# A change to a kernel

A Trainium2 kernel in Tile. Each change is traced through the code before it is run; then its result is given, and at the end why.

## The inputs

The reference program's inputs, by name, type and shape:

~~~text
x: float32 [4, 192, 128, 128]
L0_conv_w_qkv: float32 [768, 192, 1, 1]
L0_conv_w_dw: float32 [768, 1, 3, 3]
L0_conv_w_proj: float32 [192, 192, 1, 1]
L0_conv_w_fc1: float32 [12, 192, 1, 1]
L0_conv_b_fc1: float32 [12]
L0_conv_w_fc2: float32 [192, 12, 1, 1]
L0_conv_b_fc2: float32 [192]
L0_conv_temperature: float32 [8, 1, 1]
L1_conv_pos_w: float32 [192, 1, 3, 3]
L1_conv_pos_b: float32 [192]
L1_conv_qkv_w: float32 [576, 192]
L1_conv_proj_w: float32 [192, 192]
~~~

## The kernel

This version passes the check below. Parts that the changes do not touch are left out, as marked.

~~~python
from contextlib import ExitStack
import concourse.bass as bass
import concourse.tile as tile
from concourse import mybir
from concourse._compat import with_exitstack
F32 = mybir.dt.float32
BF16 = mybir.dt.bfloat16
AF = mybir.ActivationFunctionType
ALU = mybir.AluOpType
AX = mybir.AxisListType
B, C, H, W = 4, 192, 128, 128
HEADS0 = 8
CH0 = C // HEADS0
RED = 12
NPX = H * W
HALF = 96
G = 64
NG = 3
RB = 4
# ... lines 20 to 25 stand in the diff
GT = NT * 4
QR = 28
def segments(row, n=RB):
    out, done = [], 0
    while done < n:
        slot = (row + done) % RING
        length = min(n - done, RING - slot)
        out.append((slot, length, done))
        done += length
    return out
def dwconv_taps(nc, out, ring, w, row, start):
    slot = row % RING
    start(out, ring[:, slot : slot + RB, 1 : W + 1])
    for t in range(NT):
        if t == 4:
            continue
        dy, dx = t // 3 - 1, t % 3
        for slot, n, o in segments(row + dy):
            nc.vector.scalar_tensor_tensor(
                out[:, o : o + n, :],
                ring[:, slot : slot + n, dx : dx + W],
                w[:, t : t + 1],
                out[:, o : o + n, :],
                ALU.mult,
                ALU.add,
            )
def rows3(t):
    return t.rearrange("p (r w) -> p r w", w=W)
@with_exitstack
def channel_attention_then_dilated_attention(ctx: ExitStack, tc: tile.TileContext, d, out: bass.AP):
    nc = tc.nc
    x = d["x"]
    const = ctx.enter_context(tc.tile_pool(name="const", bufs=1))
    dram = ctx.enter_context(tc.tile_pool(name="dram", bufs=1, space=bass.MemoryType.DRAM))
    def load(pool, name):
# ... lines 61 to 78 stand in the diff
        wts = ctx.enter_context(tc.tile_pool(name="p1w", bufs=1))
        rings = ctx.enter_context(tc.tile_pool(name="p1r", bufs=1))
        xs_p = ctx.enter_context(tc.tile_pool(name="p1x", bufs=4))
        u_p = ctx.enter_context(tc.tile_pool(name="p1u", bufs=4))
        v_p = ctx.enter_context(tc.tile_pool(name="p1v", bufs=6))
        junk_p = ctx.enter_context(tc.tile_pool(name="p1j", bufs=2))
        st = ctx.enter_context(tc.tile_pool(name="p1s", bufs=2))
        ps_u = ctx.enter_context(tc.tile_pool(name="p1pu", bufs=6, space=bass.MemoryType.PSUM))
        ps_g = ctx.enter_context(tc.tile_pool(name="p1pg", bufs=2, space=bass.MemoryType.PSUM))
        wx, wx2, dwv = load(wts, "wx"), load(wts, "wx2"), load(wts, "dwv")
        wl, wl2, dwl = load(wts, "wl"), load(wts, "wl2"), load(wts, "dwl")
        wprojI, wprojT = load(wts, "eye"), load(wts, "wprojT")
        fc1T, bfc1, fc2T, bfc2 = (load(wts, n) for n in ("fc1T", "bfc1", "fc2T", "bfc2"))
        nc.vector.tensor_add(wprojI, wprojI, wprojT)
        ring = rings.tile([128, 3, RING, W + 2], F32, tag="ring", name="ring")
        nc.gpsimd.memset(ring, 0.0)
        for p in range(B // 2):
            im0 = 2 * p
            xsum = st.tile([128, 3, NB], F32, tag="xsum", name=f"xsum{p}")
            xcol = st.tile([128, 3, 2, H], F32, tag="xcol", name=f"xcol{p}")
            xrow = st.tile([128, 3, 3], F32, tag="xrow", name=f"xrow{p}")
            nc.gpsimd.memset(xrow, 0.0)
            if p:
                nc.gpsimd.memset(ring[:, :, RING - 1, :], 0.0)
            for i in range(NB + 1):
                if i < NB:
                    rows = slice(i * RB, (i + 1) * RB)
                    xt = xs_p.tile([128, 3, PX], F32, tag="xt", name=f"xt{p}_{i}")
                    nc.sync.dma_start(
                        xt[:, 0:2, :], x[im0 : im0 + 2, 0:128, rows, :].rearrange("b c h w -> c b (h w)")
                    )
                    for im in range(2):
                        nc.sync.dma_start(
                            xt[im * G : (im + 1) * G, 2, :], x[im0 + im, 128:C, rows, :].rearrange("c h w -> c (h w)")
                        )
                    slot = i * RB % RING
                    us = [u_p.tile([128, 3, PX], F32, tag="us", name=f"us{p}_{i}_{im}") for im in range(2)]
                    for mt in range(3):
                        cols = slice(mt * 128, (mt + 1) * 128)
                        pus = [ps_u.tile([128, PX], F32, tag="pu", name=f"pu{p}_{i}_{mt}_{im}") for im in range(2)]
                        for im in range(2):
                            nc.tensor.matmul(pus[im], wx[:, cols], xt[:, im, :], start=True, stop=False)
                        for im in range(2):
                            half = slice(im * G, (im + 1) * G)
                            nc.tensor.matmul(pus[im], wx2[half, cols], xt[half, 2, :], start=False, stop=True)
                        for im in range(2):
                            nc.scalar.copy(us[im][:, mt, :], pus[im])
                    for im in range(2):
# ... lines 127 to 132 left out
                    for im in range(2):
                        half = slice(im * G, (im + 1) * G)
# ... lines 135 to 137 left out
                    for im in range(2):
                        half = slice(im * G, (im + 1) * G)
                        nc.tensor.matmul(pus[2][half], wx[:, 2 * C + 128 :], xt[:, im, :], start=True, stop=False)
                    for im in range(2):
                        half = slice(im * G, (im + 1) * G)
# ... lines 143 to 163 left out
                for k in range(3):
                    dwconv_taps(
# ... lines 166 to 170 left out
                        lambda o, a, k=k: nc.scalar.activation(o, a, AF.Copy, scale=dwv[:, k, 4:5]),
                    )
                rows = slice(j * RB, (j + 1) * RB)
                nc.sync.dma_start(
                    v_dram[im0 : im0 + 2, 0:128, rows, :].rearrange("b c h w -> c b (h w)"), vts[:, 0:2, :]
                )
                for im in range(2):
                    nc.sync.dma_start(
                        v_dram[im0 + im, 128:C, rows, :].rearrange("c h w -> c (h w)"), vts[im * G : (im + 1) * G, 2, :]
                    )
            gate_bias(nc, st, ps_g, p, xsum, xcol, xrow, wl, wl2, dwl, fc1T, bfc1, fc2T, bfc2, wprojI, biases[p])
def gate_bias(nc, st, ps_g, p, xsum, xcol, xrow, wl, wl2, dwl, fc1T, bfc1, fc2T, bfc2, wprojI, bias):
    small = lambda shape, name: st.tile(shape, F32, tag=name, name=f"{name}{p}")
    tot = small([128, 3], "tot")
    nc.vector.reduce_sum(tot, xsum, axis=AX.X)
    col = small([128, 3, 2], "col")
    nc.vector.reduce_sum(col, xcol, axis=AX.X)
    reach = small([128, 3, 3, 3], "reach")
    cut = small([128, 3, 3, 2], "cut")
    nc.vector.tensor_sub(reach[:, :, :, 1], tot.unsqueeze(2).to_broadcast([128, 3, 3]), xrow)
    for e, c in enumerate((1, 0)):
        nc.vector.tensor_copy(cut[:, :, :, e], col[:, :, c : c + 1].to_broadcast([128, 3, 3]))
        nc.vector.tensor_sub(cut[:, :, 0, e], cut[:, :, 0, e], xcol[:, :, c, H - 1])
# ... lines 194 to 196 left out
    lt = small([HALF, 2, 2, NT], "lt")
    for im in range(2):
        half = slice(im * G, (im + 1) * G)
        pl = ps_g.tile([HALF, 2, NT], F32, tag="pg", name=f"pl{p}_{im}")
        for m in range(2):
            cols = slice(m * HALF, (m + 1) * HALF)
            nc.tensor.matmul(pl[:, m, :], wl[:, cols], taps(reach[:, im]), start=True, stop=False)
            nc.tensor.matmul(pl[:, m, :], wl2[half, cols], taps(reach[half, 2]), start=False, stop=True)
        nc.vector.tensor_mul(lt[:, :, im, :], pl, dwl)
    pool = small([HALF, 2, 2], "pool")
    nc.vector.reduce_sum(pool, lt, axis=AX.X)
    nc.vector.tensor_scalar_mul(pool, pool, 1.0 / NPX)
    pf = ps_g.tile([RED, 2], F32, tag="pg", name=f"pf{p}")
    for s in range(2):
        nc.tensor.matmul(pf, fc1T[:, s, :], pool[:, s, :], start=s == 0, stop=s == 1)
    hid = small([RED, 2], "hid")
    nc.vector.tensor_scalar(hid, pf, bfc1, 0.0, ALU.add, ALU.max)
    pf2 = ps_g.tile([HALF, 2, 2], F32, tag="pg", name=f"pf2{p}")
    for m in range(2):
        nc.tensor.matmul(pf2[:, m, :], fc2T[:, m * HALF : (m + 1) * HALF], hid, start=True, stop=True)
    gate, sig = small([HALF, 2, 2], "gate"), small([HALF, 2, 2], "sig")
    nc.vector.tensor_add(gate, pf2, bfc2.unsqueeze(2).to_broadcast([HALF, 2, 2]))
    nc.scalar.activation(sig, gate, AF.Sigmoid)
# ... lines 220 to 241 stand in the diff
        fin = ctx.enter_context(tc.tile_pool(name="paf", bufs=1))
        ps_c = ctx.enter_context(tc.tile_pool(name="papc", bufs=4, space=bass.MemoryType.PSUM))
        ps_g = ctx.enter_context(tc.tile_pool(name="papg", bufs=2, space=bass.MemoryType.PSUM))
        ps_s = ctx.enter_context(tc.tile_pool(name="paps", bufs=2, space=bass.MemoryType.PSUM))
        same, fold, ones = load(wts, "same"), load(wts, "fold"), load(wts, "ones")
        wph, tempr = load(wts, "wph"), load(wts, "temp")
        logits = fin.tile([CH0, B, HEADS0, CH0], F32, tag="logits", name="logits")
        nq = fin.tile([CH0, B, HEADS0], F32, tag="nq", name="nq")
        nk = fin.tile([CH0, B, HEADS0, CH0], F32, tag="nk", name="nk")
        def convolved(hd, which, pool):
            c0 = which * C + hd * CH0
            full = pool.tile([128, B, W, CH0], F32, tag="conv", name=f"conv{which}_{hd}")
            stats = st.tile([128, B, CH0, 6], F32, tag=f"stats{which}", name=f"stats{which}_{hd}")
            for c4 in range(0, CH0, 4):
                band = band_p.tile([128, 4, 3, 128], F32, tag="band", name=f"band{which}_{hd}_{c4}")
                nc.sync.dma_start(band, d["bands"][:, c0 + c4 : c0 + c4 + 4])
                u = u_p.tile([128, 4, B, W], F32, tag="u", name=f"u{which}_{hd}_{c4}")
                for b in range(B):
                    nc.sync.dma_start(
                        u[:, :, b, :], qk_dram[b, c0 + c4 : c0 + c4 + 4].rearrange("c h w -> h c w")
                    )
                for c in range(4):
                    pc = ps_c.tile([128, B, W], F32, tag="pc", name=f"pc{which}_{hd}_{c4}_{c}")
                    nc.tensor.matmul(pc, band[:, c, 1, :], u[:, c], start=True, stop=False)
                    nc.tensor.matmul(
                        pc[:, :, 1:W], band[:, c, 0, :], u[:, c, :, 0 : W - 1], start=False, stop=False
                    )
                    nc.tensor.matmul(
                        pc[:, :, 0 : W - 1], band[:, c, 2, :], u[:, c, :, 1:W], start=False, stop=True
                    )
                    nc.scalar.copy(full[:, :, :, c4 + c], pc)
                    for b in range(B):
                        nc.vector.bn_stats(stats[:, b, c4 + c, :], pc[:, b, :])
            flat = stats.rearrange("p b c s -> p (b c) s")
            sq = st.tile([128, B, CH0], F32, tag=f"sq{which}", name=f"sq{which}_{hd}")
# ... lines 277 to 279 left out
            nc.vector.tensor_scalar_mul(sqf, sqf, float(W // 2))
# ... lines 281 to 283 left out
        def products(hd, q, sq, k, sk):
            gram = ps_g.tile([HALF, B, HALF], F32, tag="gram", name=f"gram{hd}")
            for b in range(B):
                for w in range(0, W, 4):
                    four = lambda a: a[:, b, w : w + 4, :].rearrange("p w c -> p (w c)")
                    nc.tensor.matmul(gram[:, b, :], four(q), four(k), start=w == 0, stop=w + 4 == W)
            kept = st.tile([HALF, B, CH0, 4], F32, tag="kept", name=f"kept{hd}")
            nc.vector.tensor_mul(
                kept,
                gram.rearrange("p b (w c) -> p b c w", w=4),
                same.unsqueeze(1).unsqueeze(1).to_broadcast([HALF, B, CH0, 4]),
            )
            part = st.tile([HALF, B * CH0], F32, tag="part", name=f"part{hd}")
            nc.vector.reduce_sum(part, kept.rearrange("p b c w -> p (b c) w"), axis=AX.X)
            sm = ps_s.tile([CH0, 2 * B * CH0 + B], F32, tag="sm", name=f"sm{hd}")
            nc.tensor.matmul(sm[:, : B * CH0], fold, part, start=True, stop=True)
            nc.tensor.matmul(
                sm[:, B * CH0 : 2 * B * CH0], ones[:, :CH0], sk.rearrange("p b c -> p (b c)"), start=True, stop=True
            )
            for b in range(B):
                nc.tensor.matmul(
                    sm[:, 2 * B * CH0 + b : 2 * B * CH0 + b + 1], sq[:, b, :], ones[:, :1], start=True, stop=True
                )
            by_image = lambda a: a.rearrange("p (b c) -> p b c", b=B)
            nc.vector.tensor_copy(logits[:, :, hd, :], by_image(sm[:, : B * CH0]))
            nc.vector.tensor_copy(nk[:, :, hd, :], by_image(sm[:, B * CH0 : 2 * B * CH0]))
            nc.vector.tensor_copy(nq[:, :, hd], sm[:, 2 * B * CH0 :])
# ... lines 311 to 314 left out
        for n in (nq, nk):
            flat = n.rearrange("p b h -> p (b h)") if n is nq else n.rearrange("p b h c -> p (b h c)")
            nc.scalar.activation(flat, flat, AF.Sqrt)
            nc.vector.tensor_scalar_max(flat, flat, 1e-12)
            nc.vector.reciprocal(flat, flat)
        nc.vector.tensor_mul(nq, nq, tempr.unsqueeze(1).to_broadcast([CH0, B, HEADS0]))
        nh = B * HEADS0
        rows = logits.rearrange("p b h c -> p (b h) c")
        wide = lambda a: a.unsqueeze(2).to_broadcast([CH0, nh, CH0])
        nc.vector.tensor_mul(rows, rows, nk.rearrange("p b h c -> p (b h) c"))
        nc.vector.tensor_mul(rows, rows, wide(nq.rearrange("p b h -> p (b h)")))
        top, tot = fin.tile([CH0, nh], F32, tag="top", name="top"), fin.tile([CH0, nh], F32, tag="tot", name="tot")
        nc.vector.tensor_reduce(top, rows, AX.X, ALU.max)
        nc.vector.tensor_sub(rows, rows, wide(top))
        nc.scalar.activation(rows, rows, AF.Exp)
        nc.vector.reduce_sum(tot, rows, axis=AX.X)
        nc.vector.reciprocal(tot, tot)
        nc.vector.tensor_mul(rows, rows, wide(tot))
        for b in range(B):
            mixed = fin.tile([CH0, HEADS0, C], F32, tag="mixed", bufs=2, name=f"mixed{b}")
            for hd in range(0, HEADS0, 2):
                pm = ps_c.tile([128, B, W], F32, tag="pc", name=f"pm{b}_{hd}")
                two = pm.rearrange("p b w -> p (b w)")[:CH0, : 2 * C].rearrange("p (h o) -> p h o", h=2)
                for e in range(2):
# ... lines 339 to 551 stand in the diff
    eye = np.eye(C, dtype=f).reshape(2, HALF, C).transpose(1, 0, 2)
    pick = np.zeros((128, QR + 32), f)
    pick[np.arange(128), QR + np.arange(128) // HD1] = 1
    order = np.zeros((128, NS), f)
    for col in range(NS):
        order[col // 4 % 4 * 32 + col // 16 * 4 + col % 4, col] = 1
    spread = np.zeros((3, NT, 4, NT, 4, HD1), f)
    for t in range(NT):
        for h in range(4):
            spread[:, t, h, t, h] = 1
    import ml_dtypes
    bf = ml_dtypes.bfloat16
    return {
        "same": np.repeat(np.eye(4, dtype=f), CH0, axis=0),
        "fold": np.tile(np.eye(CH0, dtype=f), (4, 1)),
        "ones": np.ones((128, CH0), f),
        "eye": eye,
        "pick": pick,
        "order": order,
        "spread": spread.reshape(NS, NT, 128).astype(bf),
        "ident16": np.eye(128, dtype=f).astype(bf),
    }
def _laid_out(inputs):
    import numpy as np
    a = {k: np.asarray(v) for k, v in inputs.items()}
    wq = a["L0_conv_w_qkv"][:, :, 0, 0]
    dw = a["L0_conv_w_dw"][:, 0].reshape(4 * C, NT)
    wproj = a["L0_conv_w_proj"][:, :, 0, 0]
    w1 = a["L1_conv_qkv_w"]
    def halves(w):
        return w.reshape(2, HALF, -1).transpose(1, 0, 2)
# ... lines 583 to 595 stand in the diff
        return np.stack([w[:128], w[:128], rest(w)], axis=1)
    bands = np.zeros((H, 2 * C, 3, H), dw.dtype)
    taps = dw[: 2 * C].reshape(2 * C, 3, 3)
    for dy in range(3):
        o = np.arange(max(0, 1 - dy), min(H, H + 1 - dy))
        bands[o + dy - 1, :, :, o] = taps[:, dy, :]
    wx = wq[: 3 * C].T
    out = {
        "x": a["x"],
        "wx": wx[:128],
        "wx2": rest(wx),
        "bands": bands,
        "wl": wq[3 * C :].T[:128],
        "wl2": rest(wq[3 * C :].T),
        "dwl": halves(dw[3 * C :]),
        "wprojT": halves(wproj.T),
        "fc1T": halves(a["L0_conv_w_fc1"][:, :, 0, 0].T),
        "bfc1": a["L0_conv_b_fc1"].reshape(RED, 1),
        "fc2T": a["L0_conv_w_fc2"][:, :, 0, 0].T,
        "bfc2": a["L0_conv_b_fc2"].reshape(2, HALF).T,
# ... lines 616 to 626 stand in the diff
def build(arrays):
    import concourse.bacc as bacc
    nc = bacc.Bacc("TRN2", target_bir_lowering=False, num_devices=1)
    d = {
        n: nc.dram_tensor(f"in_{n}", a.shape, mybir.dt.from_np(a.dtype), kind="ExternalInput").ap()
        for n, a in arrays.items()
    }
    out = nc.dram_tensor("out_0", (B, C, H, W), F32, kind="ExternalOutput").ap()
    with tile.TileContext(nc) as tc:
        channel_attention_then_dilated_attention(tc, d, out)
    return nc
def kernel(**inputs):
    from concourse.bass_utils import run_bass_kernel_spmd
    arrays = _laid_out(inputs)
    nc = build(arrays)
    r = run_bass_kernel_spmd(nc, [{f"in_{n}": v for n, v in arrays.items()}], core_ids=[0])
    return r.results[0]["out_0"]
~~~

## The check

Each version is built for the chip and then run in the instruction-level simulator with its race detector on. The run must end, and the outputs must be finite and agree with the reference within bounds. A version can fail by a data race, a semaphore race, a deadlock, NaN or inf, wrong values, a read of memory that it has not written, or a refusal by the build. The simulator fills memory that was never written with NaN and refuses most reads of bytes that still belong to an earlier tile. Tile gives a tile its slot at its first write; tiles of one tag take their slots in the order in which the code first writes them, while other ready work may be reordered; a deadlock over slots is found when the kernel is built.

## Change 1, to the kernel above

~~~diff
--- before.py
+++ after.py
@@ -20,6 +20,7 @@
 NB = H // RB
 PX = RB * W
 RING = 12
+RING_K, RING_V = 16, 20
 NT = 9
 HD1 = 32
 NS = NG * NT * 4
@@ -61,18 +62,20 @@
         t = pool.tile(list(d[name].shape), d[name].dtype, tag=name, name=name)
         nc.sync.dma_start(t, d[name])
         return t
-    mixes, biases = [], []
+    wp1 = load(const, "wp1")
+    mix1, mix2, biases = [], [], []
+    for b in range(B):
+        mix1.append(const.tile([128, C], F32, tag=f"mix1{b}", name=f"mix1{b}"))
+        mix2.append(const.tile([128, C], F32, tag=f"mix2{b}", name=f"mix2{b}"))
+        nc.sync.dma_start(mix2[b][0:G], d["wp2"])
     for p in range(B // 2):
-        mix = const.tile([128, NG, NG, 128], F32, tag=f"mix{p}", name=f"mix{p}")
-        nc.gpsimd.memset(mix, 0.0)
-        mixes.append(mix)
         biases.append(const.tile([128, NG], F32, tag=f"bias{p}", name=f"bias{p}"))
     qk_dram = dram.tile([B, 2 * C, H, W], F32, tag="qk_dram", name="qk_dram")
     v_dram = dram.tile([B, C, H, W], F32, tag="v_dram", name="v_dram")
     mix_dram = dram.tile([B, C, C], F32, tag="mix_dram", name="mix_dram")
     project(tc, d, x, load, qk_dram, v_dram, biases)
-    channel_attention(tc, d, load, qk_dram, mix_dram, mixes)
-    second_pass(tc, d, x, load, mixes, biases, v_dram, out)
+    channel_attention(tc, d, load, qk_dram, mix_dram, mix1, mix2)
+    second_pass(tc, d, x, load, wp1, mix1, mix2, biases, v_dram, out)
 def project(tc, d, x, load, qk_dram, v_dram, biases):
     nc = tc.nc
     with ExitStack() as ctx:
@@ -220,22 +223,17 @@
     nc.vector.tensor_mul(gate, gate, sig)
     pb = ps_g.tile([128, NG], F32, tag="pg", name=f"pb{p}")
     for im in range(2):
-        for m in range(NG):
+        half = slice(im * G, (im + 1) * G)
+        for to, cols in ((pb[:, im : im + 1], slice(0, 128)), (pb[half, 2:3], slice(128, C))):
             for s in range(2):
-                nc.tensor.matmul(
-                    pb[im * G : (im + 1) * G, m : m + 1],
-                    wprojI[:, s, m * G : (m + 1) * G],
-                    gate[:, s, im : im + 1],
-                    start=s == 0,
-                    stop=s == 1,
-                )
+                nc.tensor.matmul(to, wprojI[:, s, cols], gate[:, s, im : im + 1], start=s == 0, stop=s == 1)
     nc.vector.tensor_copy(bias, pb)
-def channel_attention(tc, d, load, qk_dram, mix_dram, mixes):
+def channel_attention(tc, d, load, qk_dram, mix_dram, mix1, mix2):
     nc = tc.nc
     with ExitStack() as ctx:
         wts = ctx.enter_context(tc.tile_pool(name="paw", bufs=1))
         band_p = ctx.enter_context(tc.tile_pool(name="pab", bufs=4))
-        u_p = ctx.enter_context(tc.tile_pool(name="pau", bufs=4))
+        u_p = ctx.enter_context(tc.tile_pool(name="pau", bufs=3))
         q_p = ctx.enter_context(tc.tile_pool(name="paq", bufs=1))
         k_p = ctx.enter_context(tc.tile_pool(name="pak", bufs=1))
         st = ctx.enter_context(tc.tile_pool(name="pas", bufs=2))
@@ -339,213 +337,286 @@
                     nc.tensor.matmul(two[:, e, :], logits[:, b, hd + e, :], wph[:, hd + e, :], start=True, stop=True)
                 nc.vector.tensor_copy(mixed[:, hd : hd + 2, :], two)
             nc.sync.dma_start(mix_dram[b].rearrange("(h c) o -> c h o", c=CH0), mixed)
-            p0 = (b % 2) * G
-            for k in range(NG):
-                nc.sync.dma_start(
-                    mixes[b // 2][p0 : p0 + G, k, :, p0 : p0 + G],
-                    mix_dram[b, k * G : (k + 1) * G, :].rearrange("c (m o) -> c m o", o=G),
-                )
-def second_pass(tc, d, x, load, mixes, biases, v_dram, out):
+            nc.sync.dma_start(mix1[b], mix_dram[b, 0:128, :])
+            nc.sync.dma_start(mix2[b][G:128], mix_dram[b, 128:C, :])
+def second_pass(tc, d, x, load, wp1, mix1, mix2, biases, v_dram, out):
     nc = tc.nc
     with ExitStack() as ctx:
-        wts = ctx.enter_context(tc.tile_pool(name="p2w", bufs=1))
-        rings = ctx.enter_context(tc.tile_pool(name="p2r", bufs=1))
-        xp = ctx.enter_context(tc.tile_pool(name="p2x", bufs=3))
-        w4 = ctx.enter_context(tc.tile_pool(name="p2a", bufs=4))
-        w3 = ctx.enter_context(tc.tile_pool(name="p2b", bufs=3))
-        w2 = ctx.enter_context(tc.tile_pool(name="p2c", bufs=2))
-        w1 = ctx.enter_context(tc.tile_pool(name="p2d", bufs=1))
-        ps_c = ctx.enter_context(tc.tile_pool(name="p2pc", bufs=2, space=bass.MemoryType.PSUM))
-        ps_e = ctx.enter_context(tc.tile_pool(name="p2pe", bufs=3, space=bass.MemoryType.PSUM))
-        ps_s = ctx.enter_context(tc.tile_pool(name="p2ps", bufs=1, space=bass.MemoryType.PSUM))
-        wp, wqkv, wo = (load(wts, n) for n in ("wp", "wqkv", "wo"))
-        posw, posb = (load(wts, n) for n in ("posw", "posb"))
+        pool = lambda name, bufs, **kw: ctx.enter_context(tc.tile_pool(name=name, bufs=bufs, **kw))
+        wts, rings = pool("p2w", 1), pool("p2r", 1)
+        in_p, y_p, w5, w4, w3, w2, w1 = (
+            pool(f"p2{c}", n) for c, n in (("x", 2), ("y", 4), ("a", 5), ("b", 4), ("c", 3), ("d", 2), ("e", 1))
+        )
+        psum = lambda name, bufs: pool(name, bufs, space=bass.MemoryType.PSUM)
+        ps_c, ps_e, ps_q, ps_y, ps_s, ps_t = (
+            psum(f"p2p{c}", n) for c, n in (("c", 2), ("e", 2), ("q", 1), ("y", 1), ("s", 1), ("t", 1))
+        )
+        wq1, wq2, wo, posw, posb = (load(wts, n) for n in ("wq1", "wq2", "wo", "posw", "posb"))
         pick, order, spread, ident16 = (load(wts, n) for n in ("pick", "order", "spread", "ident16"))
         nc.vector.tensor_scalar_add(posw[:, :, 4], posw[:, :, 4], 1.0)
-        hring = rings.tile([128, NG, RING, W + 2], F32, tag="hring", name="hring")
-        kring = rings.tile([128, NG, RING, W + 6], F32, tag="kring", name="kring")
-        vring = rings.tile([128, NG, RING, W + 6], F32, tag="vring", name="vring")
+        hring = rings.tile([128, 3, RING, W + 2], F32, tag="hring", name="hring")
+        kring = rings.tile([128, NG, RING_K, W + 6], F32, tag="kring", name="kring")
+        vring = rings.tile([128, NG, RING_V, W + 6], F32, tag="vring", name="vring")
         nc.gpsimd.memset(hring, 0.0)
-        def mm3(ps, w, m, rhs, start=True, stop=True):
-            for k in range(NG):
-                nc.tensor.matmul(ps, w[:, k, m, :], rhs[k], start=start and k == 0, stop=stop and k == NG - 1)
-        for p in range(B // 2):
-            mix, bias = mixes[p], biases[p]
-            qs = {}
-            if p:
-                nc.gpsimd.memset(hring[:, :, RING - 1, :], 0.0)
-            def layer0(i):
-                xt = xp.tile([128, NG, PX], F32, tag="xt", name=f"x{p}_{i}")
-                vt = xp.tile([128, NG, PX], F32, tag="vt", name=f"v{p}_{i}")
-                for t, of in ((xt, x), (vt, v_dram)):
-                    for im in range(2):
-                        nc.sync.dma_start(
-                            t[im * G : (im + 1) * G],
-                            of[2 * p + im, :, i * RB : (i + 1) * RB, :].rearrange("(g c) h w -> c g (h w)", c=G),
-                        )
-                xt, vs = ([t[:, k, :] for k in range(NG)] for t in (xt, vt))
-                slot = i * RB % RING
-                for m in range(NG):
-                    pc = ps_c.tile([128, PX], F32, tag="pc", name=f"ph{p}_{i}_{m}")
-                    mm3(pc, wp, m, xt, stop=False)
-                    mm3(pc, mix, m, vs, start=False)
+        mm = nc.tensor.matmul
+        work, tiles = [], {}
+        halves2 = [slice(0, G), slice(G, 128)]
+        def at(t, f, *args):
+            work.append((t, len(work), f, args))
+        def runs(n, dy, size, reflect):
+            p, i = divmod(n, NB)
+            out = []
+            for o in range(RB):
+                r = i * RB + o + dy
+                if not 0 <= r < H:
+                    if not reflect:
+                        continue
+                    r = -r if r < 0 else 2 * (H - 1) - r
+                slot = (p * H + r) % size
+                if out and out[-1][0] + out[-1][1] == slot and out[-1][2] + out[-1][1] == o:
+                    out[-1][1] += 1
+                else:
+                    out.append([slot, 1, o])
+            return out
+        def loads(n):
+            p, i = divmod(n, NB)
+            rows = slice(i * RB, (i + 1) * RB)
+            t = tiles["in", n] = in_p.tile([128, 6, PX], F32, tag="in", name=f"in{n}")
+            for e, of in enumerate((x, v_dram)):
+                of = of[2 * p : 2 * p + 2, :, rows, :]
+                nc.sync.dma_start(t[:, 2 * e : 2 * e + 2, :], of[:, 0:128].rearrange("b c h w -> c b (h w)"))
+                nc.sync.dma_start(t[halves2[e], 4:6, :], of[:, 128:C].rearrange("b c h w -> c b (h w)"))
+        def plan_h(n):
+            p, i = divmod(n, NB)
+            slot = n * RB % RING
+            def product(m, j):
+                if j == 0:
+                    tiles["ph", n, m] = ps_c.tile([128, PX], F32, tag="pc", name=f"ph{n}_{m}")
+                ps, t = tiles["ph", n, m], tiles["in", n]
+                for im in range(2):
+                    if m < 2 and m != im:
+                        continue
+                    w = (wp1, mix1[2 * p + im], mix2[2 * p + im])[j]
+                    to, cols = (ps, slice(0, 128)) if m < 2 else (ps[halves2[im]], slice(128, C))
+                    mm(to, w[:, cols], t[:, 2 * j + im, :], start=j == 0, stop=j == 2)
+                if j == 2:
                     nc.scalar.activation(
-                        hring[:, m, slot : slot + RB, 1 : W + 1], rows3(pc), AF.Identity, bias=bias[:, m : m + 1]
-                    )
-                if i == NB - 1:
-                    nc.gpsimd.memset(hring[:, :, H % RING, :], 0.0)
-            def position(i):
-                ys = []
+                        hring[:, m, slot : slot + RB, 1 : W + 1],
+                        rows3(tiles.pop(("ph", n, m))),
+                        AF.Identity,
+                        bias=biases[p][:, m : m + 1],
+                    )
+            for m in range(3):
+                for j in range(3):
+                    at(n + 0.6 + 0.4 * (3 * m + j) / 9, product, m, j)
+        def plan_conv(n):
+            slot = n * RB % RING
+            def centre(k):
+                if k == 0:
+                    tiles["y", n] = y_p.tile([128, 3, PX], F32, tag="y", name=f"y{n}")
+                acc = tiles["pa", n, k] = ps_y.tile([128, PX], F32, tag="pa", name=f"pa{n}_{k}")
+                nc.scalar.activation(
+                    rows3(acc),
+                    hring[:, k, slot : slot + RB, 1 : W + 1],
+                    AF.Identity,
+                    bias=posb[:, k : k + 1],
+                    scale=posw[:, k, 4:5],
+                )
+            def tap(k, t, last):
+                acc = rows3(tiles["pa", n, k])
+                to = rows3(tiles["y", n][:, k, :]) if last else acc
+                for slot, length, o in runs(n, t // 3 - 1, RING, False):
+                    nc.vector.scalar_tensor_tensor(
+                        to[:, o : o + length, :],
+                        hring[:, k, slot : slot + length, t % 3 : t % 3 + W],
+                        posw[:, k, t : t + 1],
+                        acc[:, o : o + length, :],
+                        ALU.mult,
+                        ALU.add,
+                    )
+            for k in range(3):
+                at(n + 2 + (8 * k + 0.2) / 24, centre, k)
+                for j, t in enumerate((0, 1, 2, 6, 7, 8, 3, 5)):
+                    at(n + 2 + (8 * k + j + 0.9) / 24, tap, k, t, j == 7)
+        def project(to, n, col, j):
+            y = tiles["y", n]
+            for im in range(2):
+                half = halves2[im]
+                if j == 0:
+                    mm(to[half], wq1[:, col : col + G], y[:, im, :], start=True, stop=False)
+                else:
+                    mm(to[half], wq2[half, col : col + G], y[half, 2, :], start=False, stop=True)
+        def plan_kv(n):
+            def product(which, g, j):
+                if j == 0:
+                    tiles["pkv", n, which, g] = ps_c.tile([128, PX], F32, tag="pc", name=f"pkv{n}_{which}_{g}")
+                ps = tiles["pkv", n, which, g]
+                project(ps, n, which * C + g * G, j)
+                if j == 0:
+                    return
+                del tiles["pkv", n, which, g]
+                ring, size = (kring, RING_K) if which == 1 else (vring, RING_V)
+                slot, pad = n * RB % size, g + 1
+                rows = ring[:, g, slot : slot + RB, :]
+                nc.scalar.copy(rows[:, :, 3 : 3 + W], rows3(ps))
+                nc.gpsimd.tensor_copy(rows[:, :, 3 - pad : 3], rows[:, :, 3 + pad : 3 : -1])
+                nc.gpsimd.tensor_copy(rows[:, :, 3 + W : 3 + W + pad], rows[:, :, W + 1 : W + 1 - pad : -1])
+            for which in (1, 2):
                 for g in range(NG):
-                    y = w4.tile([128, PX], F32, tag="y", name=f"y{p}_{i}_{g}")
-                    dwconv_taps(
-                        nc,
-                        rows3(y),
-                        hring[:, g],
-                        posw[:, g, :],
-                        i * RB,
-                        lambda o, a, g=g: nc.scalar.activation(
-                            o, a, AF.Identity, bias=posb[:, g : g + 1], scale=posw[:, g, 4:5]
-                        ),
-                    )
-                    ys.append(y)
-                return ys
-            def qkv(i, ys):
-                slot = i * RB % RING
-                q = w2.tile([128, NG, PX], F32, tag="q", name=f"q{p}_{i}")
-                qs[i] = q
+                    for j in range(2):
+                        at(n + 3 + 0.6 * (6 * (which - 1) + 2 * g + j) / 12, product, which, g, j)
+        def windows(ring, size, n, g, t):
+            dil = g + 1
+            dy, dx = (t // 3 - 1) * dil, (t % 3 - 1) * dil
+            for slot, length, o in runs(n, dy, size, True):
+                yield ring[:, g, slot : slot + length, 3 + dx : 3 + dx + W], slice(o * W, (o + length) * W)
+        def plan_scores(n):
+            t0 = n + 4.65
+            def query(g):
+                q = tiles["q", n, g] = ps_q.tile([128, PX], F32, tag="q", name=f"q{n}_{g}")
+                for j in range(2):
+                    project(q, n, g * G, j)
+            def prod(g, t):
+                q = tiles["q", n, g]
+                to = tiles["prod", n, g, t] = w3.tile([128, PX], F32, tag="prod", name=f"prod{n}_{g}_{t}")
+                for win, px in windows(kring, RING_K, n, g, t):
+                    nc.vector.tensor_mul(rows3(to[:, px]), rows3(q[:, px]), win)
+            def pick_sums(g, t):
+                k = g * NT + t
+                row, quad = divmod(k, 4)
+                if k == 0:
+                    tiles["sc", n] = ps_s.tile([128, PX], F32, tag="sc", name=f"sc{n}")
+                mm(
+                    tiles["sc", n][quad * 32 : (quad + 1) * 32, :],
+                    pick[:, QR - 4 * row : QR - 4 * row + 32],
+                    tiles.pop(("prod", n, g, t)),
+                    start=row == 0,
+                    stop=k + 4 >= NG * NT,
+                )
+            for g in range(NG):
+                at(t0 + (NT * g + 0.1) / 27, query, g)
+                for t in range(NT):
+                    at(t0 + (NT * g + t + 0.5) / 27, prod, g, t)
+                    at(t0 + (NT * g + t + 2.0) / 27, pick_sums, g, t)
+        def plan_softmax(n):
+            t0 = n + 5.65
+            nh = RB * NG
+            by_tap = lambda a: a.rearrange("p r (g t f) -> p (r g) t f", t=NT, f=4)
+            over = lambda a: a.rearrange("p r (g t f) -> p (r g) f t", t=NT, f=4)
+            wide = lambda a: a.unsqueeze(2).to_broadcast([128, nh, NT, 4])
+            whole = lambda a: a.rearrange("p r (g c) -> p (r g) c", c=GT)
+            part = lambda s: tiles["parts", n][:, :, :, s, :].rearrange("p r g c -> p (r g) c")
+            def reorder():
+                s_sb = w1.tile([128, PX], F32, tag="s_sb", name=f"s{n}")
+                nc.scalar.copy(s_sb, tiles.pop(("sc", n)))
+                st = tiles["st", n] = ps_t.tile([128, RB, NS], F32, tag="st", name=f"st{n}")
+                for r in range(RB):
+                    mm(st[:, r, :], s_sb[:, r * W : (r + 1) * W], order, start=True, stop=True)
+            def top():
+                mx = tiles["mx", n] = w2.tile([128, nh, 4], F32, tag="mx", name=f"mx{n}")
+                nc.vector.tensor_reduce(mx, over(tiles["st", n]), AX.X, ALU.max)
+            def below():
+                e = tiles["e", n] = w2.tile([128, RB, NS], F32, tag="e", name=f"e{n}")
+                nc.vector.tensor_sub(by_tap(e), by_tap(tiles.pop(("st", n))), wide(tiles.pop(("mx", n))))
+                nc.scalar.activation(e, e, AF.Exp, scale=HD1**-0.5)
+            def total():
+                sm = tiles["sm", n] = w2.tile([128, nh, 4], F32, tag="sm", name=f"sm{n}")
+                nc.vector.reduce_sum(sm, over(tiles["e", n]), axis=AX.X)
+                nc.vector.reciprocal(sm, sm)
+            def divide():
+                e = tiles["e", n]
+                nc.gpsimd.tensor_mul(by_tap(e), by_tap(e), wide(tiles.pop(("sm", n))))
+            def part0():
+                tiles["parts", n] = w2.tile([128, RB, NG, 3, GT], BF16, tag="parts", name=f"parts{n}")
+                nc.scalar.copy(part(0), whole(tiles["e", n]))
+            def rest():
+                e = whole(tiles["e", n])
+                nc.gpsimd.tensor_sub(e, e, part(0))
+            def part1():
+                nc.scalar.copy(part(1), whole(tiles["e", n]))
+            def part2():
+                nc.gpsimd.tensor_sub(part(2), whole(tiles.pop(("e", n))), part(1))
+            def transposed(g):
+                parts = tiles["parts", n]
+                pe = ps_t.tile([128, RB, NS], F32, tag="st", name=f"pe{n}_{g}").bitcast(BF16)
+                pe = pe.rearrange("p r c -> p (r c)")[:NS, :PX]
+                for r in range(RB):
+                    nc.tensor.transpose(
+                        pe[:, r * W : (r + 1) * W], parts[:, r, g].rearrange("p s c -> p (s c)"), ident16
+                    )
+                e_sb = tiles["e_sb", n, g] = w2.tile([NS, PX], BF16, tag=f"e_sb{g}", name=f"e_sb{n}_{g}")
+                nc.scalar.copy(e_sb, pe)
+            for t, f in (
+                (0.045, reorder),
+                (0.07, top),
+                (0.09, below),
+                (0.14, total),
+                (0.16, divide),
+                (0.19, part0),
+                (0.21, rest),
+                (0.24, part1),
+                (0.26, part2),
+            ):
+                at(t0 + t, f)
+            for g in range(NG):
+                at(t0 + 0.31 + 0.04 * g, transposed, g)
+        def plan_mixed(n):
+            p, i = divmod(n, NB)
+            t0 = n + 6.1
+            def expand(g, t):
+                ex = tiles["ex", n, g, t] = ps_e.tile([128, PX], F32, tag="ex", name=f"ex{n}_{g}_{t}")
+                mm(ex, spread[:, t, :], tiles["e_sb", n, g], start=True, stop=True)
+            def term(g, t):
+                ex = tiles.pop(("ex", n, g, t))
+                if t == 0:
+                    to = tiles["acc", n, g] = w5.tile([128, PX], F32, tag="acc", name=f"acc{n}_{g}")
+                else:
+                    to = w4.tile([128, PX], F32, tag="term", name=f"term{n}_{g}_{t}")
+                for win, px in windows(vring, RING_V, n, g, t):
+                    nc.vector.tensor_mul(rows3(to[:, px]), rows3(ex[:, px]), win)
+                if t:
+                    acc = tiles["acc", n, g]
+                    nc.gpsimd.tensor_add(acc, acc, to)
+            def outputs(m, g):
+                if m == 0 and g == 0:
+                    tiles["o", n] = w2.tile([128, 3, PX], F32, tag="o", name=f"o{n}")
+                if g == 0:
+                    tiles["po", n, m] = [
+                        ps_c.tile([128, PX], F32, tag="pc", name=f"po{n}_{m}_{e}") for e in range(2 - m)
+                    ]
+                ps, acc, o = tiles["po", n, m], tiles["acc", n, g], tiles["o", n]
+                for im in range(2):
+                    half = halves2[im]
+                    to, cols = (ps[0][half], slice(128, C)) if m else (ps[im], slice(0, 128))
+                    mm(to, wo[half, g, cols], acc[half], start=g == 0, stop=g == NG - 1)
+                if g < NG - 1:
+                    return
+                rows = slice(i * RB, (i + 1) * RB)
+                for e in range(2 - m):
+                    nc.scalar.copy(o[:, 2 * m + e, :], ps[e])
+                if m == 0:
+                    nc.sync.dma_start(
+                        out[2 * p : 2 * p + 2, 0:128, rows, :].rearrange("b c h w -> c b (h w)"), o[:, 0:2, :]
+                    )
+                    return
+                for im in range(2):
+                    nc.sync.dma_start(
+                        out[2 * p + im, 128:C, rows, :].rearrange("c h w -> c (h w)"), o[halves2[im], 2, :]
+                    )
+            for g in range(NG):
+                for t in range(NT):
+                    at(t0 + (NT * g + t - 0.6) / 27, expand, g, t)
+                    at(t0 + (NT * g + t + 0.7) / 27, term, g, t)
+            for m in range(2):
                 for g in range(NG):
-                    pad = g + 1
-                    for which, ring in ((0, None), (1, kring), (2, vring)):
-                        pc = ps_c.tile([128, PX], F32, tag="pc", name=f"pq{p}_{i}_{g}_{which}")
-                        mm3(pc, wqkv, which * NG + g, ys)
-                        if ring is None:
-                            nc.scalar.copy(q[:, g, :], pc)
-                            continue
-                        rows = ring[:, g, slot : slot + RB, :]
-                        nc.scalar.copy(rows[:, :, 3 : 3 + W], rows3(pc))
-                        nc.gpsimd.tensor_copy(rows[:, :, 3 - pad : 3], rows[:, :, 3 + pad : 3 : -1])
-                        nc.gpsimd.tensor_copy(
-                            rows[:, :, 3 + W : 3 + W + pad], rows[:, :, W + 1 : W + 1 - pad : -1]
-                        )
-                        cols = slice(3 - pad, 3 + W + pad)
-                        if i == 0:
-                            for r in range(1, pad + 1):
-                                nc.gpsimd.tensor_copy(ring[:, g, RING - r, cols], ring[:, g, r, cols])
-            def reflect_below():
-                for g in range(NG):
-                    pad = g + 1
-                    cols = slice(3 - pad, 3 + W + pad)
-                    for ring in (kring, vring):
-                        for r in range(1, pad + 1):
-                            nc.gpsimd.tensor_copy(
-                                ring[:, g, (H - 1 + r) % RING, cols], ring[:, g, (H - 1 - r) % RING, cols]
-                            )
-            def windows(ring, i, g, t):
-                dil = g + 1
-                dy, dx = (t // 3 - 1) * dil, (t % 3 - 1) * dil
-                for slot, n, o in segments(i * RB + dy):
-                    yield ring[:, g, slot : slot + n, 3 + dx : 3 + dx + W], slice(o * W, (o + n) * W)
-            def scores(i):
-                q = qs.pop(i)
-                sc = ps_s.tile([128, PX], F32, tag="sc", name=f"sc{p}_{i}")
-                for n in range(NG * NT):
-                    g, t = divmod(n, NT)
-                    row, quad = divmod(n, 4)
-                    prod = w3.tile([128, PX], F32, tag="prod", name=f"prod{p}_{i}_{n}")
-                    for win, px in windows(kring, i, g, t):
-                        nc.vector.tensor_mul(rows3(prod[:, px]), rows3(q[:, g, px]), win)
-                    nc.tensor.matmul(
-                        sc[quad * 32 : (quad + 1) * 32, :],
-                        pick[:, QR - 4 * row : QR - 4 * row + 32],
-                        prod,
-                        start=row == 0,
-                        stop=n + 4 >= NG * NT,
-                    )
-                s_sb = w1.tile([128, PX], F32, tag="s_sb", name=f"s{p}_{i}")
-                nc.scalar.copy(s_sb, sc)
-                return s_sb
-            def softmax(i, s_sb):
-                st = ps_s.tile([128, RB, NS], F32, tag="st", name=f"st{p}_{i}")
-                for r in range(RB):
-                    nc.tensor.matmul(st[:, r, :], s_sb[:, r * W : (r + 1) * W], order, start=True, stop=True)
-                nh = RB * NG
-                e = w2.tile([128, RB, NS], F32, tag="e", name=f"e{p}_{i}")
-                mx = w2.tile([128, nh, 4], F32, tag="mx", name=f"mx{p}_{i}")
-                sm = w2.tile([128, nh, 4], F32, tag="sm", name=f"sm{p}_{i}")
-                by_tap = lambda a: a.rearrange("p r (g t f) -> p (r g) t f", t=NT, f=4)
-                over = lambda a: a.rearrange("p r (g t f) -> p (r g) f t", t=NT, f=4)
-                wide = lambda a: a.unsqueeze(2).to_broadcast([128, nh, NT, 4])
-                nc.vector.tensor_reduce(mx, over(st), AX.X, ALU.max)
-                nc.vector.tensor_sub(by_tap(e), by_tap(st), wide(mx))
-                nc.scalar.activation(e, e, AF.Exp, scale=HD1**-0.5)
-                nc.vector.reduce_sum(sm, over(e), axis=AX.X)
-                nc.vector.reciprocal(sm, sm)
-                nc.vector.tensor_mul(by_tap(e), by_tap(e), wide(sm))
-                parts = w2.tile([128, RB, NG, 3, GT], BF16, tag="parts", name=f"parts{p}_{i}")
-                part = lambda s: parts[:, :, :, s, :].rearrange("p r g c -> p (r g) c")
-                whole = e.rearrange("p r (g c) -> p (r g) c", c=GT)
-                nc.scalar.copy(part(0), whole)
-                nc.vector.tensor_sub(whole, whole, part(0))
-                nc.scalar.copy(part(1), whole)
-                nc.vector.tensor_sub(part(2), whole, part(1))
-                return parts
-            def weights(i, parts):
-                tr = []
-                for g in range(NG):
-                    pe = ps_s.tile([128, PX], BF16, tag="pe", name=f"pe{p}_{i}_{g}")
-                    for r in range(RB):
-                        nc.tensor.transpose(
-                            pe[:NS, r * W : (r + 1) * W], parts[:, r, g].rearrange("p s c -> p (s c)"), ident16
-                        )
-                    e_sb = w1.tile([NS, PX], BF16, tag=f"e_sb{g}", name=f"e_sb{p}_{i}_{g}")
-                    nc.scalar.copy(e_sb, pe[:NS, :])
-                    tr.append(e_sb)
-                return tr
-            def mixed(i, e_sb):
-                accs = []
-                for g in range(NG):
-                    acc = w4.tile([128, PX], F32, tag="acc", name=f"acc{p}_{i}_{g}")
-                    for t in range(NT):
-                        n = g * NT + t
-                        ex = ps_e.tile([128, PX], F32, tag="ex", name=f"ex{p}_{i}_{n}")
-                        nc.tensor.matmul(ex, spread[:, t, :], e_sb[g], start=True, stop=True)
-                        term = acc
-                        if t:
-                            term = w3.tile([128, PX], F32, tag="term", name=f"term{p}_{i}_{n}")
-                        for win, px in windows(vring, i, g, t):
-                            nc.vector.tensor_mul(rows3(term[:, px]), rows3(ex[:, px]), win)
-                        if t:
-                            nc.gpsimd.tensor_add(acc, acc, term)
-                    accs.append(acc)
-                for m in range(NG):
-                    pc = ps_c.tile([128, PX], F32, tag="pc", name=f"po{p}_{i}_{m}")
-                    mm3(pc, wo, m, accs)
-                    o = w3.tile([128, PX], F32, tag="o", name=f"o{p}_{i}_{m}")
-                    nc.scalar.copy(o, pc)
-                    for im in range(2):
-                        nc.sync.dma_start(
-                            out[2 * p + im, m * G : (m + 1) * G, i * RB : (i + 1) * RB, :].rearrange(
-                                "c h w -> c (h w)"
-                            ),
-                            o[im * G : (im + 1) * G, :],
-                        )
-            for i in range(1, NB + 4):
-                a = i - 4
-                if a == NB - 1:
-                    reflect_below()
-                if a >= 0:
-                    s_sb = scores(a)
-                    e = softmax(a, s_sb)
-                if 0 <= i - 1 < NB:
-                    layer0(i - 1)
-                if a >= 0:
-                    e_sb = weights(a, e)
-                ys = position(i - 2) if 0 <= i - 2 < NB else None
-                if a >= 0:
-                    mixed(a, e_sb)
-                if ys is not None:
-                    qkv(i - 2, ys)
+                    at(n + 7.2 + 0.05 * (3 * m + g), outputs, m, g)
+        for n in range(2 * NB):
+            at(n - 0.5, loads, n)
+            for plan in (plan_h, plan_conv, plan_kv, plan_scores, plan_softmax, plan_mixed):
+                plan(n)
+        with tc.manual_schedule():
+            for _, _, f, args in sorted(work, key=lambda w: w[:2]):
+                f(*args)
 def _shapes_only():
     import numpy as np
     f = np.float32
@@ -583,13 +654,6 @@
     def twice(w):
         g = w.reshape(NG, G, -1).transpose(1, 0, 2)
         return np.concatenate([g, g])
-    def pair(w):
-        m = w.shape[0] // G
-        t = w.reshape(m, G, NG, G).transpose(3, 2, 0, 1)
-        z = np.zeros((2, G, NG, m, 2, G), w.dtype)
-        z[0, :, :, :, 0] = t
-        z[1, :, :, :, 1] = t
-        return z.reshape(128, NG, m, 128)
     def rest(w):
         return np.concatenate([w[128:], w[128:]])
     def by_tile(w):
@@ -616,11 +680,13 @@
         "temp": np.broadcast_to(a["L0_conv_temperature"].reshape(1, HEADS0), (CH0, HEADS0)),
         "wph": wproj.T.reshape(HEADS0, CH0, C).transpose(1, 0, 2),
         "dwv": by_tile(dw[2 * C : 3 * C]),
-        "wp": pair(wproj),
-        "posw": twice(a["L1_conv_pos_w"].reshape(C, NT)),
-        "posb": twice(a["L1_conv_pos_b"].reshape(C, 1))[:, :, 0],
-        "wqkv": pair(w1),
-        "wo": pair(a["L1_conv_proj_w"]),
+        "wp1": wproj.T[:128],
+        "wp2": wproj.T[128:],
+        "posw": by_tile(a["L1_conv_pos_w"].reshape(C, NT)),
+        "posb": by_tile(a["L1_conv_pos_b"].reshape(C, 1))[:, :, 0],
+        "wq1": w1.T[:128],
+        "wq2": rest(w1.T),
+        "wo": twice(a["L1_conv_proj_w"].T),
         **_shapes_only(),
     }
     return {k: np.ascontiguousarray(v) for k, v in out.items()}
~~~

### Trace

1. Hunks in order.
- Constants: `RING_K, RING_V = 16, 20`.
- Top level: `mixes` become `wp1`, `mix1[b]`, `mix2[b]` ([128, 192]); `mix2[b][0:G]` is loaded from `wp2`.
- `gate_bias`: `pb` columns 0 and 1 hold channels 0:128 per image, column 2 holds channels 128:192 in halves.
- `pau` bufs 4 to 3.
- `mix1[b]` and `mix2[b][G:128]` are loaded from `mix_dram`.
- `second_pass` is rewritten as a time-sorted list under `tc.manual_schedule()`; PSUM pools c2, e2, q1, y1, s1, t1; rings run across both pairs.
- Host: `pair` goes; `wp1`, `wp2`, `wq1`, `wq2`, `wo`, `posw`, `posb` get new layouts.

2. PSUM and SBUF space. PSUM: 2+2+1+1+1+1 = 8 banks; `st` is 4·108·4 = 1728 B and `pe` shares its tag. SBUF per partition, with NS = 108:
- const 9·768 + 64 = 6976
- wq1, wq2, wo 3·2304 = 6912; posw, posb 160; pick 256; order 448; spread 2304; ident16 256; total 10336
- hring 3·12·130·4 = 18720; kring 3·16·134·4 = 25728; vring 32160
- in 2·12288 = 24576; y 4·6144 = 24576
- acc 10240; term 8192; prod 6144; s_sb 2048
- w2: 2·(192+1728+192+2592+3072+6144) = 27840

The sum is 197536 B, about 193 KiB, under the roughly 208 KiB usable. It fits.

3. `gate_bias`. im=0: column 0 (start, stop), then `pb[0:64, 2:3]`; im=1: column 1, then `pb[64:128, 2:3]`. Each group ends before the next `start`, which clears bits and leaves data. All of `pb` is written before `tensor_copy(bias, pb)`.

4. `loads` and `product`. Slots 0,1 hold x 0:128, slots 2,3 hold v 0:128, slots 4,5 hold x 128:192 on partitions 0:64 and v 128:192 on 64:128. `t[:, 2*j+im, :]` gives x with `wp1`, v with `mix1`, and the remainder with `mix2`, whose rows are `wp2` above `mix_dram[b,128:C]`. The sum is complete. For m=2 the two images write `ps[0:64]` and `ps[64:128]`, different quadrants, all with K=128, so the open groups are independent.

5. hring. H of block n lands at n+0.69 to n+0.96, slots 4n%12. The conv of block n runs n+2.0 to n+3.0 and needs rows 4n-1 to 4n+4. Block n+1 is written by n+1.96. Does block n+2, which reuses the slots of n-1, overwrite row 4n-1 too early? Channel m=0 is written at n+2.689; the dy=-1 taps for k=0 end at n+2.12. m=1 is written at 2.82 against k=1 at 2+10.9/24 = 2.45; m=2 at 2.956 against 2+18.9/24 = 2.79. The tap order `(0, 1, 2, ...)` closes it. `runs` uses `p*H + r` = 4n, agreeing with `slot = n * RB % RING`; edge rows are skipped, and the last tap, 5, has dy=0, so all of `y` is written.

6. kring and vring. K of block n is written at n+3.05 to 3.25, V at 3.35 to 3.55. Scores of n start at n+4.65, after block n+1 (n+4.25). Block n+3 overwrites n-1 at n+6.05; the last `prod` is at 4.65+26.5/27 = n+5.63. Terms run n+6.13 to n+7.09; with 5 blocks n+4 overwrites n-1 at n+7.35. Reflected rows stay in the block: r=-3 gives 3, r=130 gives 124. Window columns reach 3±dil, which the pads cover.

7. Single-slot PSUM tags. `sc`: the last `pick_sums` is at 4.65+28/27 = n+5.687, `reorder` at 5.695, the next block's first at 5.65+2/27 = 5.724. `q`: the last `prod` of g at (9g+8.5)/27 precedes the next `query` at (9g+9.1)/27. `pa`: the last tap at 8k+7.9 precedes `centre` at 8k+8.2. `st` is last read at 5.74; `pe` follows at 5.96, 6.00, 6.04, each copied at once, before `expand` at 6.078. `ex`: expand t+2 at t+1.4 follows term t at t+0.7. All are released in time.

8. Tag `pc`, 2 slots, by fractional time: pkv [0,.05], [.1,.15], [.2,.25]; po m=0 takes two tiles over [.2,.3]; pkv [.3,.35]; po m=1 [.35,.45]; ph from .6. Does pkv(1,2) hold a slot while po needs both? `outputs(n,0,0)` sits at n+7.2; pkv(n+4,1,2) j=0 at n+4+3+0.6·4/12, also n+7.2. On a tie `len(work)` puts the earlier block first: `outputs` writes `ps[0]` and `ps[1]`, filling both slots. pkv j=0 then needs a third. The po tiles are released only after g=2 at .3, whose matmuls come later on TensorE. In the other order pkv holds one slot until j=1 at .25, `ps[0]` takes the second, and `ps[1]` at .2 must wait for pkv j=1, which is later in the list. Both orders leave three live tiles for two slots; rounding of the times cannot avoid it.

9. Can reordering dissolve it? In the tie order, first writes are po_0, po_1, pkv(1,2). If the scheduler may let pkv j=0 wait and issue `outputs` g=1, g=2 ahead, the copies release both slots. `outputs` needs `acc(n,g)`, finished at n+7.09, and nothing it needs depends on pkv(n+4,1,2). In the other order, pkv j=1 could move ahead of `ps[1]`. So the cycle exists only if program order is kept. It turns on what `tc.manual_schedule()` does. The code sorts every instruction by time and issues it inside that block, which has a purpose only if the order is kept. With that order a matmul waiting for a slot blocks the matmuls whose copies free it. It first arises at n=0, time 7.2.

10. Row tiles. The Trainium skill's "PSUM — Partial Sum Buffer" warns that different row tiles may not write one bank at once. In `project` j=1, `y[0:64]` goes to `to[0:64]` and `y[64:128]` to `to[64:128]`: one bank, different quadrants. `outputs` m=1 has the same form; m=0 uses separate tiles. The measured collision is for one bank × quadrant, which these avoid; a bank-level conflict remains possible, but only at run time.

11. Other tags. `y` lives n+2.33 to n+5.32, at most 4 live. `in` lives n-0.5 to n+0.96, 2 live. `acc` of n lives to n+7.45; the next block writes at 7.13 and 7.46, within 5. `e_sb{g}` has 2 slots. GpSimd touches SBUF only; each `tap` and `prod` has one PSUM input, and PSUM writes from ScalarE and VectorE are fp32.

12. Weighing. Data layout, rings and space close. The `pc` tag holds three overlapping lifetimes on two slots at n+7.2, in either order of the tie. With the order fixed by the sorted list this is a slot deadlock found at build, ahead of the possible row-tile conflict. A pass needs the block to allow reordering around the waiting matmul. The forecast is a deadlock.

Verdict before the run: it deadlocks (chance of passing: 22 in 100).

### Result

The version deadlocked.

~~~text
DeadlockException: Deadlock detected!
Tile pkv4_1_2_12843 (needed by I-12844, InstMatmult from kernel.py::446) is waiting for a slot of tag 'pc' of pool 'p2pc' (bufs=2); all of that tag's slots are held by po0_0_0_12839, po0_0_1_12840.
Tile prod2_1_7_12866 (needed by I-12867, InstTensorTensor from kernel.py::483) is waiting for a slot of tag 'prod' of pool 'p2c' (bufs=3); all of that tag's slots are held by prod2_1_4_12816, prod2_1_5_12831, prod2_1_6_12849.
If the tiles on a line above must be live at the same time, raise bufs= for their tag or give some of them another tag.
  line 707, in kernel: nc = build(arrays)
  line 701, in build: with tile.TileContext(nc) as tc:
~~~

## Trying a fix

Step 8 found this: `po0_0_0` and `po0_0_1` hold both `pc` slots at 7.2 while `pkv4_1_2` wants one. The `prod` line follows from the blocked TensorE. Sorted order must keep the two-tile `po` interval between a `pkv` end at .25 and the next start at .3.

~~~diff
--- before.py
+++ after.py
@@ -610,5 +610,5 @@
             for m in range(2):
                 for g in range(NG):
-                    at(n + 7.2 + 0.05 * (3 * m + g), outputs, m, g)
+                    at(n + 7.26 + 0.1 * m + 0.01 * g, outputs, m, g)
         for n in range(2 * NB):
             at(n - 0.5, loads, n)
~~~

In `pc`, `po` m=0 now spans .26 to .28 and m=1 .36 to .38, inside gaps of `pkv` (.25 to .3, .35 to .4) and before `ph` at .6, so at most two tiles live and no tie remains. `acc` is complete at n+7.09 and released at n+7.38, when only one tile of the next block exists: four of five slots. Space is unchanged. The risk left is a value or tiling fault behind the deadlock. Chance of passing: 85 in 100.

The patched version passed the check.

The pass confirms that moving the `outputs` times clears the slot deadlock; the patched version was not run on a chip. The patch removes the overlap of the three tiles, and it does so by moving times alone. It gives up the spread of the output matmuls among the `pkv` products. "must keep" is too strong: `pkv` ends at .55 and `ph` starts at .6, and that gap would hold them too by the same count (not run).

## Why change 1 failed

The rule is the slot count: tiles of one tag that are live together in the issued order cannot outnumber `bufs`. It comes from the code and the message. Before the change each `pc` tile was opened, filled by `mm3` and copied out before the code wrote the next one, so two slots were enough. The sorted list removed that nesting.

On a chip. The build stops while the instructions are being ordered, so no program exists and nothing reaches a chip.

The trace in hindsight. Step 8 decided it and holds: the tie order it gives, `outputs` first and then the pkv product, is the one that the message shows, and step 9's first occurrence at block 0 agrees. Step 9 inferred from the sorted list that order is kept under `tc.manual_schedule()`; the deadlock shows that the waiting matmul was not bypassed. Step 8's list omits the pkv products at .4 and .5, which does not alter the finding. The row-tile writes of step 10 remain in the patched version, which moves only times, so the check does not object to them.

To carry over. When a change orders instructions by hand-set times, lay out every tile of a shared tag, in PSUM or SBUF, from first write to last read, across blocks, and count the live ones against `bufs`. A step that opens two tiles at once leaves no slot of a two-slot tag for any product timed inside its span.
